# MLP tail reworked: second-bank-first order in layers 1 and 2, layer 3 moved inside the next tile's layer 1, and a column-shaped output stored tile by tile

A Trainium2 kernel in raw Bass, reviewed for correctness before it was run.

## The reference

~~~python
import numpy as np
import jax
import jax.numpy as jnp
def _softmax(x, axis=-1):
    return jax.nn.softmax(x, axis=axis)
def _gelu(x):
    return jax.nn.gelu(x, approximate=True)
def _silu(x):
    return jax.nn.silu(x)
def _sigmoid(x):
    return jax.nn.sigmoid(x)
def _layernorm(x, axis=-1, eps=1e-05):
    m = jnp.mean(x, axis=axis, keepdims=True)
    v = jnp.var(x, axis=axis, keepdims=True)
    return (x - m) / jnp.sqrt(v + eps)
def _scatter_add(tgt, idx, src, axis=0):
    return tgt.at[idx].add(src)
def _segment_sum(src, seg, n):
    return jax.ops.segment_sum(src, seg, n)
kernel_name = 'mk_dlrm_tower_d1_rec_r8_c0591b'
def setup_inputs(seed: int=0):
    np.random.seed(seed)
    _w = jnp.asarray
    def _rec_inputs():
        import jax
        import jax.numpy as jnp
        _tk = jax.random.key(seed)
        ids = jnp.stack([jax.random.randint(jax.random.fold_in(_tk, 200 + f), (512,), 0, v, jnp.int32) for f, v in enumerate([125000, 1000, 1000, 12500, 1000, 1000, 12500, 1250, 12500, 12500, 12500, 1000, 1250, 1000, 1000, 12500, 1000, 12500, 1250, 12500, 12500, 1250, 1000, 1000, 1000, 1000])], axis=1)
        tbl_0 = 0.05 * jax.random.normal(jax.random.fold_in(_tk, 500 + 0), (125000, 128), jnp.float32)
        tbl_1 = 0.05 * jax.random.normal(jax.random.fold_in(_tk, 500 + 1), (1000, 128), jnp.float32)
        tbl_2 = 0.05 * jax.random.normal(jax.random.fold_in(_tk, 500 + 2), (1000, 128), jnp.float32)
        tbl_3 = 0.05 * jax.random.normal(jax.random.fold_in(_tk, 500 + 3), (12500, 128), jnp.float32)
        tbl_4 = 0.05 * jax.random.normal(jax.random.fold_in(_tk, 500 + 4), (1000, 128), jnp.float32)
        tbl_5 = 0.05 * jax.random.normal(jax.random.fold_in(_tk, 500 + 5), (1000, 128), jnp.float32)
        tbl_6 = 0.05 * jax.random.normal(jax.random.fold_in(_tk, 500 + 6), (12500, 128), jnp.float32)
        tbl_7 = 0.05 * jax.random.normal(jax.random.fold_in(_tk, 500 + 7), (1250, 128), jnp.float32)
        tbl_8 = 0.05 * jax.random.normal(jax.random.fold_in(_tk, 500 + 8), (12500, 128), jnp.float32)
        tbl_9 = 0.05 * jax.random.normal(jax.random.fold_in(_tk, 500 + 9), (12500, 128), jnp.float32)
        tbl_10 = 0.05 * jax.random.normal(jax.random.fold_in(_tk, 500 + 10), (12500, 128), jnp.float32)
        tbl_11 = 0.05 * jax.random.normal(jax.random.fold_in(_tk, 500 + 11), (1000, 128), jnp.float32)
        tbl_12 = 0.05 * jax.random.normal(jax.random.fold_in(_tk, 500 + 12), (1250, 128), jnp.float32)
        tbl_13 = 0.05 * jax.random.normal(jax.random.fold_in(_tk, 500 + 13), (1000, 128), jnp.float32)
        tbl_14 = 0.05 * jax.random.normal(jax.random.fold_in(_tk, 500 + 14), (1000, 128), jnp.float32)
        tbl_15 = 0.05 * jax.random.normal(jax.random.fold_in(_tk, 500 + 15), (12500, 128), jnp.float32)
        tbl_16 = 0.05 * jax.random.normal(jax.random.fold_in(_tk, 500 + 16), (1000, 128), jnp.float32)
        tbl_17 = 0.05 * jax.random.normal(jax.random.fold_in(_tk, 500 + 17), (12500, 128), jnp.float32)
        tbl_18 = 0.05 * jax.random.normal(jax.random.fold_in(_tk, 500 + 18), (1250, 128), jnp.float32)
        tbl_19 = 0.05 * jax.random.normal(jax.random.fold_in(_tk, 500 + 19), (12500, 128), jnp.float32)
        tbl_20 = 0.05 * jax.random.normal(jax.random.fold_in(_tk, 500 + 20), (12500, 128), jnp.float32)
        tbl_21 = 0.05 * jax.random.normal(jax.random.fold_in(_tk, 500 + 21), (1250, 128), jnp.float32)
        tbl_22 = 0.05 * jax.random.normal(jax.random.fold_in(_tk, 500 + 22), (1000, 128), jnp.float32)
        tbl_23 = 0.05 * jax.random.normal(jax.random.fold_in(_tk, 500 + 23), (1000, 128), jnp.float32)
        tbl_24 = 0.05 * jax.random.normal(jax.random.fold_in(_tk, 500 + 24), (1000, 128), jnp.float32)
        tbl_25 = 0.05 * jax.random.normal(jax.random.fold_in(_tk, 500 + 25), (1000, 128), jnp.float32)
        _rk = jax.random.fold_in(_tk, 7)
        r_bottom_output = -0.000520686 + 1.00062 * jax.random.normal(jax.random.fold_in(_rk, 101), (512, 128), jnp.float32)
        W_top1 = 0.0456912 * jax.random.normal(jax.random.fold_in(_tk, 801), (479, 512), jnp.float32)
        W_top2 = 0.0441942 * jax.random.normal(jax.random.fold_in(_tk, 802), (512, 256), jnp.float32)
        W_top3 = 0.0625 * jax.random.normal(jax.random.fold_in(_tk, 803), (256, 1), jnp.float32)
        b_top1 = jnp.zeros((512,), jnp.float32)
        b_top2 = jnp.zeros((256,), jnp.float32)
        return (r_bottom_output, ids, tbl_0, tbl_1, tbl_2, tbl_3, tbl_4, tbl_5, tbl_6, tbl_7, tbl_8, tbl_9, tbl_10, tbl_11, tbl_12, tbl_13, tbl_14, tbl_15, tbl_16, tbl_17, tbl_18, tbl_19, tbl_20, tbl_21, tbl_22, tbl_23, tbl_24, tbl_25, W_top1, b_top1, W_top2, b_top2, W_top3)
    r_bottom_output, ids, tbl_0, tbl_1, tbl_2, tbl_3, tbl_4, tbl_5, tbl_6, tbl_7, tbl_8, tbl_9, tbl_10, tbl_11, tbl_12, tbl_13, tbl_14, tbl_15, tbl_16, tbl_17, tbl_18, tbl_19, tbl_20, tbl_21, tbl_22, tbl_23, tbl_24, tbl_25, W_top1, b_top1, W_top2, b_top2, W_top3 = _rec_inputs()
    def _L0_rec_setup():
        import jax, jax.numpy as jnp
        import numpy as np
        NUM_FEATURES = 27
        _TRIU_I, _TRIU_J = np.triu_indices(NUM_FEATURES, k=1)
        key = jax.random.key(seed)
        k1, k2 = jax.random.split(key)
        bottom_output = jax.random.normal(k1, (2048, 128), dtype=jnp.float32)
        embeddings = jax.random.normal(k2, (2048, 26, 128), dtype=jnp.float32)
        return {'bottom_output': bottom_output, 'embeddings': embeddings}
    _L0_rec_all = _L0_rec_setup()
    _L0_rec_in = {k: v for k, v in _L0_rec_all.items() if k in ()}
    del _L0_rec_all
    return {'r_bottom_output': r_bottom_output, 'ids': ids, 'tbl_0': tbl_0, 'tbl_1': tbl_1, 'tbl_2': tbl_2, 'tbl_3': tbl_3, 'tbl_4': tbl_4, 'tbl_5': tbl_5, 'tbl_6': tbl_6, 'tbl_7': tbl_7, 'tbl_8': tbl_8, 'tbl_9': tbl_9, 'tbl_10': tbl_10, 'tbl_11': tbl_11, 'tbl_12': tbl_12, 'tbl_13': tbl_13, 'tbl_14': tbl_14, 'tbl_15': tbl_15, 'tbl_16': tbl_16, 'tbl_17': tbl_17, 'tbl_18': tbl_18, 'tbl_19': tbl_19, 'tbl_20': tbl_20, 'tbl_21': tbl_21, 'tbl_22': tbl_22, 'tbl_23': tbl_23, 'tbl_24': tbl_24, 'tbl_25': tbl_25, 'W_top1': W_top1, 'b_top1': b_top1, 'W_top2': W_top2, 'b_top2': b_top2, 'W_top3': W_top3}
def reference(r_bottom_output, ids, tbl_0, tbl_1, tbl_2, tbl_3, tbl_4, tbl_5, tbl_6, tbl_7, tbl_8, tbl_9, tbl_10, tbl_11, tbl_12, tbl_13, tbl_14, tbl_15, tbl_16, tbl_17, tbl_18, tbl_19, tbl_20, tbl_21, tbl_22, tbl_23, tbl_24, tbl_25, W_top1, b_top1, W_top2, b_top2, W_top3):
    import jax
    import jax.numpy as jnp
    def _L0_rec_ref(bottom_output, embeddings):
        import jax, jax.numpy as jnp
        import numpy as np
        NUM_FEATURES = 27
        _TRIU_I, _TRIU_J = np.triu_indices(NUM_FEATURES, k=1)
        all_emb = jnp.concatenate([bottom_output[:, None, :], embeddings], axis=1)
        gram = jnp.einsum('bfd,bgd->bfg', all_emb, all_emb)
        return gram[:, _TRIU_I, _TRIU_J]
    e = jnp.stack([tbl_0[ids[:, 0]], tbl_1[ids[:, 1]], tbl_2[ids[:, 2]], tbl_3[ids[:, 3]], tbl_4[ids[:, 4]], tbl_5[ids[:, 5]], tbl_6[ids[:, 6]], tbl_7[ids[:, 7]], tbl_8[ids[:, 8]], tbl_9[ids[:, 9]], tbl_10[ids[:, 10]], tbl_11[ids[:, 11]], tbl_12[ids[:, 12]], tbl_13[ids[:, 13]], tbl_14[ids[:, 14]], tbl_15[ids[:, 15]], tbl_16[ids[:, 16]], tbl_17[ids[:, 17]], tbl_18[ids[:, 18]], tbl_19[ids[:, 19]], tbl_20[ids[:, 20]], tbl_21[ids[:, 21]], tbl_22[ids[:, 22]], tbl_23[ids[:, 23]], tbl_24[ids[:, 24]], tbl_25[ids[:, 25]]], axis=1)
    z = _L0_rec_ref(r_bottom_output, e)
    z = z.reshape(z.shape[0], -1)
    h = jnp.concatenate([z, r_bottom_output], axis=1)
    h = jnp.maximum(h @ W_top1 + b_top1, 0.0)
    h = jnp.maximum(h @ W_top2 + b_top2, 0.0)
    y = h @ W_top3
    return y
_drawn_inputs = setup_inputs
def setup_inputs(seed=0):
    import zlib
    import numpy as np
    out = dict(_drawn_inputs(seed))
    spreads = {'b_top1': (0.0, 0.1), 'b_top2': (0.0, 0.1)}
    factors = {}
    for name, (base, spread) in spreads.items():
        noise = np.random.default_rng([zlib.crc32(name.encode()), seed]).standard_normal(out[name].shape)
        drawn = base * np.exp(spread * noise) if base else spread * noise
        out[name] = jnp.asarray(drawn.astype(out[name].dtype))
    for name, factor in factors.items():
        out[name] = (out[name] * factor).astype(out[name].dtype)
    return out
~~~

## The kernel before

This version passed the check below.

~~~python
import concourse.bass as bass
from concourse import mybir
from contextlib import ExitStack
BATCH, DIM, TABLES = 512, 128, 26
FEATURES = TABLES + 1
SLOTS = 32
TILE = 128
TILES = BATCH // TILE
HID1, HID2 = 512, 256
TURN = 4
STRIPS = 4
STRIP_ITEMS = TILE // STRIPS
BANDS = (FEATURES - 1) // 2
FIRSTS_PER_CHUNK = 9
CHUNKS = FEATURES // FIRSTS_PER_CHUNK
CHUNK_ROWS = FIRSTS_PER_CHUNK * BANDS
BIAS_ROW = CHUNK_ROWS
SMALL = [1, 2, 4, 5, 11, 13, 14, 16, 22, 23, 24, 25]
BIG = [7, 12]
BIG_COUPLES = [2]
PICKED = SMALL[:4] + BIG + SMALL[4:]
PICKS = len(PICKED)
COUPLES = PICKS // 2
GATHERED = [f for f in range(TABLES) if f not in PICKED]
ORDER = PICKED + GATHERED
SMALL_ROWS, BIG_ROWS = 1000, 1250
RPP, BIG_RPP = -(-SMALL_ROWS // 128), -(-BIG_ROWS // 128)
RAWS = 3
WARM_UP = 14
HALF = RPP // 2
FIRST_G = 1 + PICKS
TURNS = [list(range(i, min(i + TURN, FEATURES))) for i in range(FIRST_G, FEATURES, TURN)]
NT = len(TURNS)
def rpp(i):
    return BIG_RPP if i // 2 in BIG_COUPLES else RPP
def places(i):
    half = rpp(i) // 2
    return list(range(half, rpp(i))) + list(range(1, half)) + [0]
def dve_onehots(j):
    return sum((2 if k == 0 else 1) * (rpp(2 * k) - 1) for k in range(j))
def act_onehots(j):
    return sum(2 if k == 0 else 1 for k in range(j))
AFTER_PICK = {2: [(0, 0)], 3: [(0, 1)], 4: [(0, 2)], 6: [(1, 0)], 7: [(1, 1)], 8: [(1, 2)], 10: [(2, 0)], 11: [(2, 1)],
              13: [(2, 2)]}
TAIL_TURNS = [(3, 0), ("z", 0), (3, 1), ("z", 1), (3, 2), ("z", 2), ("z", 3)]
TURN_ORDER = [rows for i in range(PICKS) for rows in AFTER_PICK.get(i, [])] + TAIL_TURNS
PLACE = {what: n for n, what in enumerate(TURN_ORDER)}
BY_ACT = [n < len(TURN_ORDER) - len(TAIL_TURNS) for n in range(len(TURN_ORDER))]
COPIES = [BY_ACT[:n + 1].count(BY_ACT[n]) for n in range(len(TURN_ORDER))]
def dlrm_tower(nc, bottom_turned, ids, picked_ids, picked, tables, w1, w2, b2, w3, out):
    f32, f32r, i32 = mybir.dt.float32, mybir.dt.float32r, mybir.dt.int32
    ALU, ACT = mybir.AluOpType, mybir.ActivationFunctionType
    with ExitStack() as ctx:
        def sb(name, shape, dt=f32):
            return ctx.enter_context(nc.sbuf_tensor(name, shape, dt))
        def ps(name, shape):
            return ctx.enter_context(nc.psum_tensor(name, shape, f32))
        def sem(name):
            return ctx.enter_context(nc.semaphore(name))
        ids_all = sb("ids_all", [128, TILES, TABLES], i32)
        ids_wide = [sb(f"ids_wide{i}", [128, 2, BATCH], i32) for i in range(2)]
        row_int = sb("row_int", [128, RPP + BIG_RPP], i32)
        row_of = sb("row_of", [128, RPP + BIG_RPP])
        minus_row = sb("minus_row", [128, RPP + BIG_RPP])
        distance = sb("distance", [128, 2, BATCH])
        table_raw = [sb(f"table_raw{i}", [128, BIG_RPP, DIM]) for i in range(RAWS)]
        table_hi = [sb(f"table_hi{i}", [128, BIG_RPP, DIM], f32r) for i in range(2)]
        table_lo = [sb(f"table_lo{i}", [128, BIG_RPP, DIM], f32r) for i in range(2)]
        onehot = [sb(f"onehot{i}", [128, RPP, 2, BATCH], f32r) for i in range(2)]
        bottom_t = sb("bottom_t", [128, BATCH])
        rows = [sb(f"rows{i}", [128, FEATURES - FIRST_G, DIM]) for i in range(2)]
        features = sb("features", [128, BATCH // 2, FEATURES, 2])
        grams = sb("grams", [128, FEATURES - 1 + BANDS, SLOTS])
        bands = [sb(f"bands{i}", [128, CHUNKS, CHUNK_ROWS]) for i in range(2)]
        pairs = [sb(f"pairs{i}", [128, CHUNKS, TILE]) for i in range(2)]
        ident = sb("ident", [128, 128])
        with nc.sbuf_tensor("onehot_far", [128, BIG_RPP - RPP, 2, BATCH], f32r) as onehot_far:
            pass
        w1_sb = sb("w1_sb", [128, CHUNKS + 1, HID1])
        w2_sb = sb("w2_sb", [128, HID1 // 128, HID2])
        b2_sb = sb("b2_sb", [128, HID2 // 128])
        w3_sb = sb("w3_sb", [128, HID2 // 128])
        h1 = sb("h1", [128, HID1 // 128, TILE])
        h2 = sb("h2", [128, HID2 // 128, TILE])
        y_sb = distance[0:1, 0, :]
        turn_ps = [ps(f"turn_ps{i}", [128, TURN, TILE]) for i in range(2)]
        prod_ps = [ps(f"prod_ps{i}", [128, STRIP_ITEMS, SLOTS]) for i in range(2)]
        mlp_ps = [ps(f"mlp_ps{i}", [128, 4, TILE]) for i in range(2)]
        pick_ps = mlp_ps
        def first_row(i):
            return RPP if rpp(i) > RPP else 0
        def onehot_of(i, c):
            if c < RPP:
                return onehot[i // 2 % 2][:, c, :, :]
            return onehot_far[:, c - RPP, :, :]
        ids_in = sem("ids_in")
        first_wide_in = sem("first_wide_in")
        wide_in = [sem(f"wide_in{i}") for i in range(2)]
        first_half_in = sem("first_half_in")
        first_hi_ready = sem("first_hi_ready")
        first_lo_ready = sem("first_lo_ready")
        table_in = [sem(f"table_in{i}") for i in range(RAWS)]
        bottom_in = sem("bottom_in")
        w1_in = sem("w1_in")
        mlp_in = sem("mlp_in")
        rows_in = [[sem(f"rows_in{i}_{g}") for g in range(NT)] for i in range(2)]
        ident_zero = sem("ident_zero")
        ident_ready = sem("ident_ready")
        row_int_ready = sem("row_int_ready")
        row_of_ready = sem("row_of_ready")
        minus_row_ready = sem("minus_row_ready")
        distance_ready = sem("distance_ready")
        onehot_act = sem("onehot_act")
        hi_ready = sem("hi_ready")
        lo_ready = sem("lo_ready")
        onehot_ready = sem("onehot_ready")
        picked_done = sem("picked_done")
        picks_ready = sem("picks_ready")
        fills_ready = sem("fills_ready")
        warm_ready = sem("warm_ready")
        bottom_ready = sem("bottom_ready")
        turned = sem("turned")
        turn_dve = sem("turn_dve")
        turn_act = sem("turn_act")
        prods_done = sem("prods_done")
        grams_ready = sem("grams_ready")
        bands_ready = sem("bands_ready")
        h1_done = sem("h1_done")
        h1_ready = sem("h1_ready")
        h2_done = sem("h2_done")
        h2_ready = sem("h2_ready")
        y_done = sem("y_done")
        y_ready = sem("y_ready")
        out_done = sem("out_done")
        block = ctx.enter_context(nc.Block())
        @block.sync
        def _(sp):
            sp.dma_start(ids_all[:], ids).then_inc(ids_in, 16)
            sp.dma_start(table_raw[0][:, HALF:RPP, :], picked[0][:, HALF:RPP, :]).then_inc(first_half_in, 16)
            sp.dma_start(table_raw[0][:, 0:HALF, :], picked[0][:, 0:HALF, :]).then_inc(table_in[0], 16)
            sp.dma_start(ids_wide[0][:, 1, :], picked_ids[0][1].partition_broadcast(128)).then_inc(wide_in[0], 16)
            for i in range(1, PICKS):
                if i % 2 == 1 and i + 1 < PICKS:
                    j = (i + 1) // 2
                    if j >= 2:
                        sp.wait_ge(onehot_ready, dve_onehots(j - 1))
                        sp.wait_ge(distance_ready, act_onehots(j - 1))
                    sp.dma_start(ids_wide[j % 2][:], picked_ids[j].partition_broadcast(128)).then_inc(wide_in[j % 2], 16)
                if i >= RAWS:
                    sp.wait_ge(lo_ready, i - RAWS + 1)
                    sp.wait_ge(hi_ready, i - RAWS + 1)
                sp.dma_start(table_raw[i % RAWS][:, 0:rpp(i), :], picked[i]).then_inc(table_in[i % RAWS], 16)
                if i == 2:
                    sp.dma_start(bottom_t[:], bottom_turned).then_inc(bottom_in, 16)
            sp.wait_ge(picked_done, 2 * BIG_COUPLES[-1] + 2)
            for c in range(CHUNKS + 1):
                sp.dma_start(w1_sb[:, c, :], w1[128 * c:128 * c + 128, :]).then_inc(w1_in, 16)
            sp.dma_start(w2_sb[:], w2.rearrange("(c p) n -> p c n", p=128)).then_inc(mlp_in, 16)
            sp.dma_start(b2_sb[:], b2).then_inc(mlp_in, 16)
            sp.dma_start(w3_sb[:], w3).then_inc(mlp_in, 16)
            sp.wait_ge(y_ready, TILES)
            sp.dma_start(out.rearrange("b n -> n b"), y_sb).then_inc(out_done, 16)
            sp.wait_ge(out_done, 16)
        @block.gpsimd
        def _(pool):
            nc.gpsimd.iota(row_int[:, 0:RPP], pattern=[[1, RPP]], base=0, channel_multiplier=RPP
                           ).then_inc(row_int_ready, 1)
            nc.gpsimd.iota(row_int[:, RPP:], pattern=[[1, BIG_RPP]], base=0, channel_multiplier=BIG_RPP
                           ).then_inc(row_int_ready, 1)
            nc.gpsimd.memset(ident[:], 0.0).then_inc(ident_zero, 1)
            pool.wait_ge(ident_zero, 1)
            nc.gpsimd.affine_select(out=ident[:], in_=ident[:], compare_op=ALU.not_equal, fill=1.0, base=0,
                                    pattern=[[-1, 128]], channel_multiplier=1).then_inc(ident_ready, 1)
            pool.wait_ge(ids_in, 16)
            for t in range(TILES):
                for g, turn in enumerate(TURNS):
                    if t >= 2:
                        pool.wait_ge(turned, PLACE[(t - 2, g)] + 1)
                    for slot in turn:
                        table = ORDER[slot - 1]
                        nc.gpsimd.indirect_dma_start(
                            out=rows[t % 2][:, slot - FIRST_G, :], out_offset=None, in_=tables[table],
                            in_offset=bass.IndirectOffsetOnAxis(ap=ids_all[:, t, table:table + 1], axis=0),
                        ).then_inc(rows_in[t % 2][g], 16)
        def copy_turned(engine_copy, n):
            what, part = TURN_ORDER[n]
            if what == "z":
                return engine_copy(pairs[part % 2][0:CHUNK_ROWS, :, :], turn_ps[n % 2][0:CHUNK_ROWS, 0:CHUNKS, :])
            slots = TURNS[part]
            dst = features[:, bass.ts(what, TILE // 2), slots[0]:slots[-1] + 1, :].rearrange("p b f i -> p f b i")
            return engine_copy(dst, turn_ps[n % 2][:, 0:len(slots), :].rearrange("p f (b i) -> p f b i", i=2))
        @block.vector
        def _(dve):
            def low_half(i, begin, end):
                return nc.vector.tensor_tensor(table_lo[i % 2][:, begin:end, :], table_raw[i % RAWS][:, begin:end, :],
                                               table_hi[i % 2][:, begin:end, :].bitcast(f32), ALU.subtract)
            def pick_operands(i):
                j = i // 2
                if i == 0:
                    dve.wait_ge(first_wide_in, 16)
                elif i == 1 or i % 2 == 0:
                    dve.wait_ge(wide_in[j % 2], 16 * (j // 2 + 1))
                if i % 2 == 0 and j >= 2:
                    dve.wait_ge(picked_done, 2 * (j - 1))
                for c in places(i)[:-1]:
                    row = row_of[:, first_row(i) + c:first_row(i) + c + 1]
                    if j == 0:
                        nc.vector.tensor_scalar(onehot[0][:, c, i, :], ids_wide[0][:, i, :], row,
                                                None, ALU.is_equal).then_inc(onehot_ready, 1)
                    elif i % 2 == 0:
                        nc.vector.tensor_scalar(onehot_of(i, c), ids_wide[j % 2][:], row,
                                                None, ALU.is_equal).then_inc(onehot_ready, 1)
                if i == 0:
                    dve.wait_ge(first_half_in, 16)
                    dve.wait_ge(first_hi_ready, 1)
                    low_half(0, HALF, RPP).then_inc(first_lo_ready, 1)
                dve.wait_ge(table_in[i % RAWS], 16 * (i // RAWS + 1))
                dve.wait_ge(hi_ready, i + 1)
                if i >= 2:
                    dve.wait_ge(picked_done, i - 1)
                low_half(i, 0, HALF if i == 0 else rpp(i)).then_inc(lo_ready, 1)
            def turn_out(n):
                dve.wait_ge(turned, n + 1)
                copy_turned(nc.vector.tensor_copy, n).then_inc(turn_dve, 1)
            def grams_out(t):
                dve.wait_ge(prods_done, t + 1)
                by_second = prod_ps[t % 2][:].rearrange("p m c -> p c m")
                if t >= 1:
                    dve.wait_ge(bands_ready, 2 * t)
                nc.vector.transpose(grams[:, 0:FEATURES - 1, :], by_second[:, 1:FEATURES, :]
                                    ).then_inc(grams_ready, 1)
                nc.vector.transpose(grams[:, FEATURES - 1:, :], by_second[:, 0:BANDS, :]
                                    ).then_inc(grams_ready, 1)
            nc.vector.memset(h1[:, 0, :], 0.0).then_inc(warm_ready, 1)
            dve.wait_ge(row_int_ready, 2)
            nc.vector.tensor_copy(row_of[:], row_int[:]).then_inc(row_of_ready, 1)
            for i in range(2):
                nc.vector.memset(pairs[i][96:128, :, :], 1.0).then_inc(fills_ready, 1)
                nc.vector.memset(prod_ps[i][:], 0.0).then_inc(fills_ready, 1)
            dve.wait_ge(row_of_ready, 1)
            for i in range(PICKS):
                pick_operands(i)
            dve.wait_ge(fills_ready, 4)
            grams_out(0)
            turn_out(PLACE[(3, 0)])
            turn_out(PLACE[("z", 0)])
            grams_out(1)
            turn_out(PLACE[(3, 1)])
            turn_out(PLACE[("z", 1)])
            grams_out(2)
            turn_out(PLACE[(3, 2)])
            turn_out(PLACE[("z", 2)])
            grams_out(3)
            turn_out(PLACE[("z", 3)])
        @block.scalar
        def _(act):
            def table_high(i):
                j = i // 2
                minus = minus_row[:, first_row(i):first_row(i) + 1]
                if i == 0:
                    act.wait_ge(first_wide_in, 16)
                elif i == 1 or i % 2 == 0:
                    act.wait_ge(wide_in[j % 2], 16 * (j // 2 + 1))
                if i % 2 == 0 and j >= 1:
                    act.wait_ge(onehot_act, act_onehots(j))
                if j == 0:
                    nc.scalar.activation(distance[:, i, :], ids_wide[0][:, i, :], ACT.Abs, bias=minus
                                         ).then_inc(distance_ready, 1)
                elif i % 2 == 0:
                    nc.scalar.activation(distance[:], ids_wide[j % 2][:], ACT.Abs, bias=minus
                                         ).then_inc(distance_ready, 1)
                if i == 0:
                    act.wait_ge(first_half_in, 16)
                    nc.scalar.copy(table_hi[0][:, HALF:RPP, :], table_raw[0][:, HALF:RPP, :]
                                   ).then_inc(first_hi_ready, 1)
                act.wait_ge(table_in[i % RAWS], 16 * (i // RAWS + 1))
                if i >= 2:
                    act.wait_ge(picked_done, i - 1)
                end = HALF if i == 0 else rpp(i)
                nc.scalar.copy(table_hi[i % 2][:, 0:end, :], table_raw[i % RAWS][:, 0:end, :]).then_inc(hi_ready, 1)
                if j == 0:
                    act.wait_ge(distance_ready, i + 1)
                    nc.scalar.activation(onehot[0][:, 0, i, :], distance[:, i, :], ACT.Relu, bias=1.0, scale=-4.0
                                         ).then_inc(onehot_act, 1)
                elif i % 2 == 0:
                    act.wait_ge(distance_ready, act_onehots(j + 1))
                    if j >= 2:
                        act.wait_ge(picked_done, 2 * (j - 1))
                    nc.scalar.activation(onehot[j % 2][:, 0, :, :], distance[:], ACT.Relu, bias=1.0, scale=-4.0
                                         ).then_inc(onehot_act, 1)
            def pick_out(i):
                act.wait_ge(picked_done, i + 1)
                nc.scalar.copy(features[:, :, 1 + i, :],
                               pick_ps[i % 2][:].rearrange("p a (b i) -> p (a b) i", i=2)
                               ).then_inc(picks_ready, 1)
            def turn_out(n):
                act.wait_ge(turned, n + 1)
                copy_turned(nc.scalar.copy, n).then_inc(turn_act, 1)
            def bands_out(t):
                gram = grams[:]
                for half, (begin, end) in enumerate(((0, 1), (1, CHUNKS))):
                    act.wait_ge(grams_ready, 2 * t + half + 1)
                    band = bass.AP(gram.tensor, gram.offset + (SLOTS + 1) * FIRSTS_PER_CHUNK * begin,
                                   [gram.ap[0], [SLOTS + 1, FIRSTS_PER_CHUNK * (end - begin)], [SLOTS, BANDS]])
                    nc.scalar.copy(bands[t % 2][:, begin:end, :].rearrange("p q (f d) -> p (q f) d", d=BANDS), band
                                   ).then_inc(bands_ready, 1)
            def h1_out(t, bank):
                act.wait_ge(h1_done, 2 * t + bank + 1)
                nc.scalar.activation(h1[:, 2 * bank:2 * bank + 2, :], mlp_ps[bank][:, 0:2, :], ACT.Relu
                                     ).then_inc(h1_ready, 1)
            def h2_out(t, bank):
                act.wait_ge(h2_done, 2 * t + bank + 1)
                nc.scalar.activation(h2[:, bank, :], mlp_ps[bank][:, 2, :], ACT.Relu, bias=b2_sb[:, bank:bank + 1]
                                     ).then_inc(h2_ready, 1)
            def y_out(t):
                act.wait_ge(y_done, t + 1)
                nc.scalar.copy(y_sb[:, bass.ts(t, TILE)], mlp_ps[0][0:1, 3, :]).then_inc(y_ready, 1)
            act.dma_start(ids_wide[0][:, 0, :], picked_ids[0][0].partition_broadcast(128)).then_inc(first_wide_in, 16)
            act.wait_ge(row_int_ready, 2)
            nc.scalar.activation(minus_row[:], row_int[:], ACT.Copy, scale=-1.0).then_inc(minus_row_ready, 1)
            act.wait_ge(minus_row_ready, 1)
            for i in range(PICKS + 2):
                if i < PICKS:
                    table_high(i)
                if i == 3:
                    act.wait_ge(bottom_in, 16)
                    nc.scalar.copy(features[:, :, 0, :], bottom_t[:].rearrange("p (b i) -> p b i", i=2)).then_inc(bottom_ready, 1)
                for rows_of in AFTER_PICK.get(i - 2, []):
                    turn_out(PLACE[rows_of])
                if 1 <= i <= PICKS:
                    pick_out(i - 1)
            act.wait_ge(fills_ready, 4)
            act.wait_ge(mlp_in, 48)
            act.wait_ge(onehot_act, act_onehots(COUPLES))
            bands_out(0)
            bands_out(1)
            h1_out(0, 0)
            h1_out(0, 1)
            h2_out(0, 0)
            h2_out(0, 1)
            y_out(0)
            bands_out(2)
            h1_out(1, 0)
            h1_out(1, 1)
            h2_out(1, 0)
            h2_out(1, 1)
            y_out(1)
            bands_out(3)
            h1_out(2, 0)
            h1_out(2, 1)
            h2_out(2, 0)
            h2_out(2, 1)
            y_out(2)
            h1_out(3, 0)
            h1_out(3, 1)
            h2_out(3, 0)
            h2_out(3, 1)
            y_out(3)
        @block.tensor
        def _(pe):
            def pick(i):
                if i == 0:
                    pe.wait_ge(first_hi_ready, 1)
                else:
                    pe.wait_ge(hi_ready, i + 1)
                if i >= 2:
                    pe.wait_ge(picks_ready, i - 1)
                acc = pick_ps[i % 2][:].rearrange("p a b -> p (a b)")
                for n, c in enumerate(places(i)):
                    if i == 0 and n == HALF:
                        pe.wait_ge(hi_ready, 1)
                    before = dve_onehots(i // 2) + (RPP - 1 if i == 1 else 0)
                    if c == 0:
                        pe.wait_ge(onehot_act, i + 1 if i < 2 else act_onehots(i // 2 + 1))
                    elif i % 2 == 0 or i == 1:
                        pe.wait_ge(onehot_ready, before + n + 1)
                    nc.tensor.matmul(acc, table_hi[i % 2][:, c, :], onehot_of(i, c)[:, i % 2, :],
                                     start=(n == 0), stop=False)
                if i == 0:
                    pe.wait_ge(first_lo_ready, 1)
                else:
                    pe.wait_ge(lo_ready, i + 1)
                for n, c in enumerate(places(i)):
                    if i == 0 and n == HALF:
                        pe.wait_ge(lo_ready, 1)
                    last = nc.tensor.matmul(acc, table_lo[i % 2][:, c, :], onehot_of(i, c)[:, i % 2, :],
                                            start=False, stop=(n == rpp(i) - 1))
                last.then_inc(picked_done, 1)
            def copied(n):
                pe.wait_ge(turn_act if BY_ACT[n] else turn_dve, COPIES[n])
            def turn_bank_free(n):
                if n >= 2:
                    copied(n - 2)
            def turn(t, g):
                n = PLACE[(t, g)]
                pe.wait_ge(rows_in[t % 2][g], 16 * len(TURNS[g]) * (t // 2 + 1))
                turn_bank_free(n)
                for i, slot in enumerate(TURNS[g]):
                    last = nc.tensor.transpose(turn_ps[n % 2][:, i, :], rows[t % 2][:, slot - FIRST_G, :], ident[:])
                last.then_inc(turned, 1)
            def products(t, half):
                if half == 0:
                    for g in range(NT):
                        copied(PLACE[(t, g)])
                    if t >= 2:
                        pe.wait_ge(grams_ready, 2 * (t - 1))
                for m in range(STRIP_ITEMS // 2 * half, STRIP_ITEMS // 2 * (half + 1)):
                    for s in range(STRIPS):
                        b = TILE * t + STRIP_ITEMS * s + m
                        item = features[:, b // 2, :, b % 2]
                        last = nc.tensor.matmul(prod_ps[t % 2][32 * s:32 * s + FEATURES, m, 0:FEATURES],
                                                item, item, start=True, stop=True)
                if half == 1:
                    last.then_inc(prods_done, 1)
            def pairs_turn(t):
                n = PLACE[("z", t)]
                turn_bank_free(n)
                for q in range(CHUNKS):
                    if q < 2:
                        pe.wait_ge(bands_ready, 2 * t + q + 1)
                    last = nc.tensor.transpose(turn_ps[n % 2][0:CHUNK_ROWS, q, :], bands[t % 2][:, q, :], ident[:])
                last.then_inc(turned, 1)
            def layer1_units(t, n, c, start, stop):
                rhs = bottom_t[:, bass.ts(t, TILE)] if c == CHUNKS else pairs[t % 2][:, c, :]
                return nc.tensor.matmul(mlp_ps[n // 2][:, n % 2, :], w1_sb[:, c, 128 * n:128 * n + 128], rhs,
                                        start=start, stop=stop, skip_group_check=True)
            def layer1(t):
                for n in (2, 3, 0, 1):
                    if n == 0 and t >= 1:
                        pe.wait_ge(y_ready, t)
                    layer1_units(t, n, CHUNKS, n % 2 == 0, False)
                copied(PLACE[("z", t)])
                for n in range(4):
                    for c in range(CHUNKS):
                        last = layer1_units(t, n, c, False, c == CHUNKS - 1)
                    if n % 2 == 1:
                        last.then_inc(h1_done, 1)
            def layer2(t):
                for m in range(2):
                    for c in range(4):
                        if m == 0 and c % 2 == 0:
                            pe.wait_ge(h1_ready, 2 * t + c // 2 + 1)
                        last = nc.tensor.matmul(mlp_ps[m][:, 2, :], w2_sb[:, c, 128 * m:128 * m + 128], h1[:, c, :],
                                                start=(c == 0), stop=(c == 3))
                    last.then_inc(h2_done, 1)
            def layer3(t):
                for m in range(2):
                    pe.wait_ge(h2_ready, 2 * t + m + 1)
                    last = nc.tensor.matmul(mlp_ps[0][0:1, 3, :], w3_sb[:, m:m + 1], h2[:, m, :],
                                            start=(m == 0), stop=(m == 1))
                last.then_inc(y_done, 1)
            pe.wait_ge(warm_ready, 1)
            for _ in range(WARM_UP):
                nc.tensor.matmul(turn_ps[0][:, 0, :], h1[:, 0, :], h1[:, 0, :], start=True, stop=True)
            for i in range(PICKS):
                pick(i)
                for rows_of in AFTER_PICK.get(i, []):
                    if rows_of == (0, 0):
                        pe.wait_ge(ident_ready, 1)
                    turn(*rows_of)
            pe.wait_ge(fills_ready, 4)
            pe.wait_ge(bottom_ready, 1)
            pe.wait_ge(picks_ready, PICKS)
            products(0, 0)
            products(0, 1)
            turn(3, 0)
            products(1, 0)
            pairs_turn(0)
            products(1, 1)
            turn(3, 1)
            pe.wait_ge(w1_in, 16 * (CHUNKS + 1))
            pe.wait_ge(mlp_in, 48)
            layer1(0)
            products(2, 0)
            pairs_turn(1)
            layer2(0)
            layer3(0)
            products(2, 1)
            turn(3, 2)
            layer1(1)
            products(3, 0)
            pairs_turn(2)
            layer2(1)
            layer3(1)
            products(3, 1)
            layer1(2)
            pairs_turn(3)
            layer2(2)
            layer3(2)
            layer1(3)
            layer2(3)
            layer3(3)
_GATHERED = [f"tbl_{f}" for f in GATHERED]
def kernel(**inputs):
    import numpy as _np
    import concourse.bacc as _bacc
    from concourse import mybir as _mybir
    from concourse.bass_utils import run_bass_kernel_spmd as _run
    arrays = {n: _np.ascontiguousarray(inputs[n]) for n in ["W_top2"] + _GATHERED}
    arrays["bottom_turned"] = _np.ascontiguousarray(_np.asarray(inputs["r_bottom_output"]).T)
    for n in ("b_top2", "W_top3"):
        arrays[n] = _np.ascontiguousarray(_np.asarray(inputs[n]).reshape(HID2 // 128, 128).T)
    ids = _np.asarray(inputs["ids"])
    arrays["picked_ids"] = _np.ascontiguousarray(ids[:, PICKED].T).reshape(COUPLES, 2, BATCH)
    small = _np.zeros((len(SMALL), 128 * RPP, DIM), _np.float32)
    for i, f in enumerate(SMALL):
        small[i, :SMALL_ROWS] = _np.asarray(inputs[f"tbl_{f}"])
    arrays["picked_small"] = small.reshape(len(SMALL), 128, RPP, DIM)
    big = _np.zeros((len(BIG), 128 * BIG_RPP, DIM), _np.float32)
    for i, f in enumerate(BIG):
        big[i, :BIG_ROWS] = _np.asarray(inputs[f"tbl_{f}"])
    arrays["picked_big"] = big.reshape(len(BIG), 128, BIG_RPP, DIM)
    arrays["ids"] = _np.ascontiguousarray(ids.reshape(TILES, TILE, TABLES).transpose(1, 0, 2))
    w = _np.asarray(inputs["W_top1"])
    w1 = _np.zeros(((CHUNKS + 1) * 128, HID1), w.dtype)
    pair_row = _np.zeros((FEATURES, FEATURES), _np.int64)
    first, second = _np.triu_indices(FEATURES, k=1)
    pair_row[first, second] = pair_row[second, first] = _np.arange(len(first))
    feature = _np.array([0] + [1 + f for f in ORDER])
    one = _np.repeat(_np.arange(FEATURES), BANDS)
    other = (one + 1 + _np.tile(_np.arange(BANDS), FEATURES)) % FEATURES
    for q in range(CHUNKS):
        part = slice(CHUNK_ROWS * q, CHUNK_ROWS * (q + 1))
        w1[128 * q:128 * q + CHUNK_ROWS] = w[pair_row[feature[one[part]], feature[other[part]]]]
    w1[BIAS_ROW] = _np.asarray(inputs["b_top1"])
    w1[128 * CHUNKS:] = w[len(first):]
    arrays["W_top1"] = w1
    nc = _bacc.Bacc("TRN2", target_bir_lowering=False, num_devices=1)
    ap = {n: nc.dram_tensor(f"in_{n}_dram", a.shape, _mybir.dt.from_np(a.dtype), kind="ExternalInput").ap()
          for n, a in arrays.items()}
    out = nc.dram_tensor("out_0_dram", (BATCH, 1), _mybir.dt.float32, kind="ExternalOutput").ap()
    dlrm_tower(nc, ap["bottom_turned"], ap["ids"], ap["picked_ids"],
               [ap["picked_big"][BIG.index(f)] if f in BIG else ap["picked_small"][SMALL.index(f)] for f in PICKED],
               {f: ap[f"tbl_{f}"] for f in GATHERED}, ap["W_top1"], ap["W_top2"],
               ap["b_top2"], ap["W_top3"], out)
    r = _run(nc, [{f"in_{n}_dram": a for n, a in arrays.items()}], core_ids=[0])
    return r.results[0]["out_0_dram"]
~~~

## The change

The change shortens the serial tail of the three-layer MLP. Layer 1 finishes the bank of hidden blocks 2 and 3 first, so ScalarE can evacuate it while TensorE fills the other bank, and layer 2 consumes the blocks in that same order. Layer 3 of one tile is issued inside layer 1 of the next, where its wait for `h2` is covered by matmuls that need nothing from it. The final product now has `h2` stationary and one moving column, so each tile's result is a [128, 1] column that is copied and stored as soon as it is ready.

~~~diff
--- before.py
+++ after.py
@@ -81,9 +81,9 @@
         b2_sb = sb("b2_sb", [128, HID2 // 128])
         w3_sb = sb("w3_sb", [128, HID2 // 128])
         h1 = sb("h1", [128, HID1 // 128, TILE])
         h2 = sb("h2", [128, HID2 // 128, TILE])
-        y_sb = distance[0:1, 0, :]
+        y_sb = sb("y_sb", [128, TILES])
         turn_ps = [ps(f"turn_ps{i}", [128, TURN, TILE]) for i in range(2)]
         prod_ps = [ps(f"prod_ps{i}", [128, STRIP_ITEMS, SLOTS]) for i in range(2)]
         mlp_ps = [ps(f"mlp_ps{i}", [128, 4, TILE]) for i in range(2)]
         pick_ps = mlp_ps
@@ -157,11 +157,12 @@
                 sp.dma_start(w1_sb[:, c, :], w1[128 * c:128 * c + 128, :]).then_inc(w1_in, 16)
             sp.dma_start(w2_sb[:], w2.rearrange("(c p) n -> p c n", p=128)).then_inc(mlp_in, 16)
             sp.dma_start(b2_sb[:], b2).then_inc(mlp_in, 16)
             sp.dma_start(w3_sb[:], w3).then_inc(mlp_in, 16)
-            sp.wait_ge(y_ready, TILES)
-            sp.dma_start(out.rearrange("b n -> n b"), y_sb).then_inc(out_done, 16)
-            sp.wait_ge(out_done, 16)
+            for t in range(TILES):
+                sp.wait_ge(y_ready, t + 1)
+                sp.dma_start(out[bass.ts(t, TILE), :], y_sb[:, t:t + 1]).then_inc(out_done, 16)
+            sp.wait_ge(out_done, 16 * TILES)
         @block.gpsimd
         def _(pool):
             nc.gpsimd.iota(row_int[:, 0:RPP], pattern=[[1, RPP]], base=0, channel_multiplier=RPP
                            ).then_inc(row_int_ready, 1)
@@ -304,18 +305,18 @@
                                    [gram.ap[0], [SLOTS + 1, FIRSTS_PER_CHUNK * (end - begin)], [SLOTS, BANDS]])
                     nc.scalar.copy(bands[t % 2][:, begin:end, :].rearrange("p q (f d) -> p (q f) d", d=BANDS), band
                                    ).then_inc(bands_ready, 1)
             def h1_out(t, bank):
-                act.wait_ge(h1_done, 2 * t + bank + 1)
+                act.wait_ge(h1_done, 2 * t + (1 - bank) + 1)
                 nc.scalar.activation(h1[:, 2 * bank:2 * bank + 2, :], mlp_ps[bank][:, 0:2, :], ACT.Relu
                                      ).then_inc(h1_ready, 1)
             def h2_out(t, bank):
                 act.wait_ge(h2_done, 2 * t + bank + 1)
                 nc.scalar.activation(h2[:, bank, :], mlp_ps[bank][:, 2, :], ACT.Relu, bias=b2_sb[:, bank:bank + 1]
                                      ).then_inc(h2_ready, 1)
             def y_out(t):
                 act.wait_ge(y_done, t + 1)
-                nc.scalar.copy(y_sb[:, bass.ts(t, TILE)], mlp_ps[0][0:1, 3, :]).then_inc(y_ready, 1)
+                nc.scalar.copy(y_sb[:, t:t + 1], mlp_ps[0][:, 3, 0:1]).then_inc(y_ready, 1)
             act.dma_start(ids_wide[0][:, 0, :], picked_ids[0][0].partition_broadcast(128)).then_inc(first_wide_in, 16)
             act.wait_ge(row_int_ready, 2)
             nc.scalar.activation(minus_row[:], row_int[:], ACT.Copy, scale=-1.0).then_inc(minus_row_ready, 1)
             act.wait_ge(minus_row_ready, 1)
@@ -333,27 +334,27 @@
             act.wait_ge(mlp_in, 48)
             act.wait_ge(onehot_act, act_onehots(COUPLES))
             bands_out(0)
             bands_out(1)
+            h1_out(0, 1)
             h1_out(0, 0)
-            h1_out(0, 1)
             h2_out(0, 0)
             h2_out(0, 1)
             y_out(0)
             bands_out(2)
+            h1_out(1, 1)
             h1_out(1, 0)
-            h1_out(1, 1)
             h2_out(1, 0)
             h2_out(1, 1)
             y_out(1)
             bands_out(3)
+            h1_out(2, 1)
             h1_out(2, 0)
-            h1_out(2, 1)
             h2_out(2, 0)
             h2_out(2, 1)
             y_out(2)
+            h1_out(3, 1)
             h1_out(3, 0)
-            h1_out(3, 1)
             h2_out(3, 0)
             h2_out(3, 1)
             y_out(3)
         @block.tensor
@@ -424,30 +425,33 @@
                 rhs = bottom_t[:, bass.ts(t, TILE)] if c == CHUNKS else pairs[t % 2][:, c, :]
                 return nc.tensor.matmul(mlp_ps[n // 2][:, n % 2, :], w1_sb[:, c, 128 * n:128 * n + 128], rhs,
                                         start=start, stop=stop, skip_group_check=True)
             def layer1(t):
-                for n in (2, 3, 0, 1):
-                    if n == 0 and t >= 1:
+                for bank in (1, 0):
+                    if bank == 0 and t >= 1:
                         pe.wait_ge(y_ready, t)
-                    layer1_units(t, n, CHUNKS, n % 2 == 0, False)
-                copied(PLACE[("z", t)])
-                for n in range(4):
-                    for c in range(CHUNKS):
-                        last = layer1_units(t, n, c, False, c == CHUNKS - 1)
-                    if n % 2 == 1:
-                        last.then_inc(h1_done, 1)
+                    for n in (2 * bank, 2 * bank + 1):
+                        layer1_units(t, n, CHUNKS, n % 2 == 0, False)
+                    if bank == 1 and t >= 1:
+                        layer3(t - 1)
+                    if bank == 1:
+                        copied(PLACE[("z", t)])
+                    for n in (2 * bank, 2 * bank + 1):
+                        for c in range(CHUNKS):
+                            last = layer1_units(t, n, c, False, c == CHUNKS - 1)
+                    last.then_inc(h1_done, 1)
             def layer2(t):
                 for m in range(2):
-                    for c in range(4):
-                        if m == 0 and c % 2 == 0:
-                            pe.wait_ge(h1_ready, 2 * t + c // 2 + 1)
+                    for n, c in enumerate((2, 3, 0, 1)):
+                        if m == 0 and n % 2 == 0:
+                            pe.wait_ge(h1_ready, 2 * t + n // 2 + 1)
                         last = nc.tensor.matmul(mlp_ps[m][:, 2, :], w2_sb[:, c, 128 * m:128 * m + 128], h1[:, c, :],
-                                                start=(c == 0), stop=(c == 3))
+                                                start=(n == 0), stop=(n == 3))
                     last.then_inc(h2_done, 1)
             def layer3(t):
                 for m in range(2):
                     pe.wait_ge(h2_ready, 2 * t + m + 1)
-                    last = nc.tensor.matmul(mlp_ps[0][0:1, 3, :], w3_sb[:, m:m + 1], h2[:, m, :],
+                    last = nc.tensor.matmul(mlp_ps[0][:, 3, 0:1], h2[:, m, :], w3_sb[:, m:m + 1],
                                             start=(m == 0), stop=(m == 1))
                 last.then_inc(y_done, 1)
             pe.wait_ge(warm_ready, 1)
             for _ in range(WARM_UP):
@@ -473,21 +477,18 @@
             layer1(0)
             products(2, 0)
             pairs_turn(1)
             layer2(0)
-            layer3(0)
             products(2, 1)
             turn(3, 2)
             layer1(1)
             products(3, 0)
             pairs_turn(2)
             layer2(1)
-            layer3(1)
             products(3, 1)
             layer1(2)
             pairs_turn(3)
             layer2(2)
-            layer3(2)
             layer1(3)
             layer2(3)
             layer3(3)
 _GATHERED = [f"tbl_{f}" for f in GATHERED]
~~~

## The check

The check is the build for the chip, then a run in the instruction-level simulator with its race detector on. The run must end, and the outputs must be finite and agree with the reference within bounds. The ways it can end:

A. it passes
B. a data race: two accesses to the same memory (SBUF, PSUM or DRAM) that nothing orders, a PSUM bank conflict among them
C. a semaphore race: a wait that different increments can meet, or an increment or clear that is not ordered with a wait and can change what the wait sees
D. deadlock or hang: instructions wait on each other for ever, whether the build finds the cycle, the simulator stops, or the run times out
E. NaN or inf turns up in an output or on the way
F. wrong values: finite, but they differ from the reference by more than the check allows
G. a read of memory that was never written or still holds another tile's data, or an access out of bounds
H. the build refuses the kernel: no space, an operand or instruction that the hardware rules do not allow, or a check of the builder such as low-precision accumulation
I. the chip stops the program with an error

## The review, before the run

**Banks.** `mlp_ps[i]` is [128, 4, 128] fp32, which is 2 KiB per partition and so exactly one PSUM bank. Bank 0 holds layer 1 blocks 0 and 1, layer 2 `m=0` and y. Bank 1 holds blocks 2 and 3 and layer 2 `m=1`. The Trainium skill's PSUM page says that a TensorE write and a ScalarE read of one bank and quadrant collide even at different columns, so ordering must hold per bank.

**Layer 2 against `h1_out(t, 0)`: least trusted.**
- Layer 1 now signals bank 1 as `h1_done` = 2t+1 and bank 0 as 2t+2. `h1_out` waits on `2 * t + (1 - bank) + 1`, which matches.
- ScalarE runs `h1_out(t, 1)` and then `h1_out(t, 0)`, so `h1_ready` = 2t+1 means only that bank 1 has been read.
- Layer 2 takes c in `(2, 3, 0, 1)`. For `m == 0` its first wait is `h1_ready` ≥ 2t+1, then c=2 and c=3 write `mlp_ps[0][:, 2, :]`. The wait for 2t+2 comes only before c=0.
- Nothing therefore orders those two matmuls after ScalarE's read of `mlp_ps[0][:, 0:2, :]`. The old order 0, 1, 2, 3 made the first wait prove that bank 0 had been evacuated.
- At t=3 `layer2(3)` directly follows `layer1(3)`. `h1_ready` is probably already 7 while TensorE finishes bank 0. The last bank 0 matmul then releases ScalarE's read of bank 0 just as TensorE begins writing it.

**Layer 1 against `h2_out(t-1, 1)`.**
- Formerly `layer3(t-1)` preceded `layer1(t)`, and its waits on `h2_ready` up to 2t proved that bank 1 had been read.
- Now `layer1(t)` issues both bank 1 bottom-output matmuls before `layer3(t - 1)`. They write `mlp_ps[1]` while `h2_out(t-1, 1)` may be reading `mlp_ps[1][:, 2, :]`.
- For t=1, the waits in between are `rows_in` and the copy of turn 11. Neither follows `h2_out(0, 1)`.
- For t=3, `layer1(3)` follows `layer2(2)` with no wait at all.

Neither conflict shares bytes. `start=True` clears written-bits and leaves data, so the arithmetic would come out right if the overlap were ignored. The fault is one of bank ordering.

**Checked and found safe.**
- Accumulation: `layer3(t-1)` clears bank 0's bits before layer 1 opens a group there. Block 0 starts bank 0 only after `y_ready` ≥ t, and block 1 then finds clear bits and overwrites.
- `layer3` writes bank 0 only after `h2_ready` 2t+1 (for its own t), so `h2_out(t, 0)` has read it.
- Layer 2 `m=1` writes bank 1 after both `h1_ready` waits.
- `h1` reuse: `h1_out(t+1, ·)` waits for an `h1_done` issued after `layer2(t)`. `h2` reuse: `layer2(t+1)` follows `layer3(t)` in TensorE order.
- Deadlock: `layer3(0)` inside `layer1(1)` needs `h2_out(0, ·)`, which needs only `layer2(0)`. `y_out(0)` then frees `bands_out(2)` for `pairs_turn(2)`. Copy z1 comes before `grams_out(2)` on VectorE, so no cycle forms. Tiles 2 and 3 follow the same pattern.
- Counts: `h1_done` 8, `h2_done` 8, `y_done` 4, `y_ready` 4. The four output DMAs add 64 to `out_done`, and SP waits for 64.
- Output: `h2[:, m, :]` stationary with `w3_sb[:, m:m + 1]` moving gives [128, 1], item by partition, matching `out[bass.ts(t, TILE), :]`. Each y column is written before its DMA, and later copies touch other columns.
- SBUF: the named tensors total about 210.7 kB per partition of about 212,800 usable bytes. `y_sb` adds 16 bytes.
- Numerics: the same fp32 sums, with layer 2's terms in another order.

The remaining doubt is whether the detector judges PSUM by bank or only by bytes. The old code's wait on `y_ready` before block 0, whose bytes are disjoint from y, suggests the bank rule is being observed.

Chances: A 0.16, B 0.76, C 0.02, D 0.01, E 0.01, F 0.01, G 0.01, H 0.01, I 0.01.

Forecast: B.

## The result

The version failed with a data race.

~~~text
PsumBankConflict: PSUM bank conflict (core 0): PE WRITE(mlp_ps0) and the earlier Activation READ(mlp_ps0) both use PSUM bank 6, partitions 0-31, and nothing orders them: the earlier instruction is Activation instruction #63 and engine PE is only synchronized with Activation instructions through #62. Two engines may not access one 2048-byte PSUM bank within the same 32-partition quadrant at the same time, reads included and whether or not their bytes overlap (here partitions 0-127 on Activation and 0-127 on PE): the bank is one single-ported RAM per partition and the hardware does not arbitrate. On trn2 the NEFF runs to completion and NRT reports TRAINIUM_NC_ERROR_TYPE_PSUM_COLLISION (NRT_EXEC_COMPLETED_WITH_ERR, code 1004), a colliding read can return corrupted data and a colliding Activation or DVE write is mostly dropped; measured for every pairing of a PE write, an Activation read or write and a DVE read or write in one block, clean across quadrants and across banks. Order the two with a semaphore wait, or put them on different banks. (neuron-cc's scheduler fences such pairs, in a pass concourse does not run; Tile serializes the accesses to each PSUM bank.)
Prior Instruction I-606 : ACT Activation wait:S[h1_done]>=2 out=[dt.float32@h1_set:[[512, 128], [1, 256]]] in=[dt.float32@mlp_ps0_set:[[512, 128], [1, 256]], 0, 1, 0] func=ActivationFunctionType.Relu  update:S[h1_ready]++1
Current Instruction I-1444 :  PE Matmult wait:S[h1_ready]>=1 out=[dt.float32@mlp_ps0_set+256:[[512, 128], [1, 128]]] in=[dt.float32@h1_set+256:[[512, 128], [1, 128]], dt.float32@w2_sb_set+512:[[1024, 128], [1, 128]]] start_tensor_calc=True stop_tensor_calc=False tile_size=(128, 128) tile_position=(0, 0) 
~~~

## The repair

A later version passed the same check. Against the failing version:

~~~diff
--- before.py
+++ after.py
@@ -310,7 +310,7 @@
                 nc.scalar.activation(h1[:, 2 * bank:2 * bank + 2, :], mlp_ps[bank][:, 0:2, :], ACT.Relu
                                      ).then_inc(h1_ready, 1)
             def h2_out(t, bank):
-                act.wait_ge(h2_done, 2 * t + bank + 1)
+                act.wait_ge(h2_done, 2 * t + (1 - bank) + 1)
                 nc.scalar.activation(h2[:, bank, :], mlp_ps[bank][:, 2, :], ACT.Relu, bias=b2_sb[:, bank:bank + 1]
                                      ).then_inc(h2_ready, 1)
             def y_out(t):
@@ -337,25 +337,25 @@
             bands_out(1)
             h1_out(0, 1)
             h1_out(0, 0)
+            h2_out(0, 1)
             h2_out(0, 0)
-            h2_out(0, 1)
             y_out(0)
             bands_out(2)
             h1_out(1, 1)
             h1_out(1, 0)
+            h2_out(1, 1)
             h2_out(1, 0)
-            h2_out(1, 1)
             y_out(1)
             bands_out(3)
             h1_out(2, 1)
             h1_out(2, 0)
+            h2_out(2, 1)
             h2_out(2, 0)
-            h2_out(2, 1)
             y_out(2)
             h1_out(3, 1)
             h1_out(3, 0)
+            h2_out(3, 1)
             h2_out(3, 0)
-            h2_out(3, 1)
             y_out(3)
         @block.tensor
         def _(pe):
@@ -427,7 +427,9 @@
                                         start=start, stop=stop, skip_group_check=True)
             def layer1(t):
                 for bank in (1, 0):
-                    if bank == 0 and t >= 1:
+                    if t >= 1 and bank == 1:
+                        pe.wait_ge(h2_ready, 2 * t - 1)
+                    elif t >= 1:
                         pe.wait_ge(y_ready, t)
                     for n in (2 * bank, 2 * bank + 1):
                         layer1_units(t, n, CHUNKS, n % 2 == 0, False)
@@ -440,16 +442,16 @@
                             last = layer1_units(t, n, c, False, c == CHUNKS - 1)
                     last.then_inc(h1_done, 1)
             def layer2(t):
-                for m in range(2):
+                for m in (1, 0):
                     for n, c in enumerate((2, 3, 0, 1)):
-                        if m == 0 and n % 2 == 0:
+                        if m == 1 and n % 2 == 0:
                             pe.wait_ge(h1_ready, 2 * t + n // 2 + 1)
                         last = nc.tensor.matmul(mlp_ps[m][:, 2, :], w2_sb[:, c, 128 * m:128 * m + 128], h1[:, c, :],
                                                 start=(n == 0), stop=(n == 3))
                     last.then_inc(h2_done, 1)
             def layer3(t):
+                pe.wait_ge(h2_ready, 2 * t + 2)
                 for m in range(2):
-                    pe.wait_ge(h2_ready, 2 * t + m + 1)
                     last = nc.tensor.matmul(mlp_ps[0][:, 3, 0:1], h2[:, m, :], w3_sb[:, m:m + 1],
                                             start=(m == 0), stop=(m == 1))
                 last.then_inc(y_done, 1)
~~~

## Which parts matter

Each of these was run through the same check:

- the repair without its part at lines 313 to 313 (from `act.wait_ge(h2_done, 2 * t + bank + 1)`) of the failing version: passed the check
- the repair without its part at lines 357 to 358 (from `h2_out(3, 0)`) of the failing version: passed the check
- only the part of the repair at lines 443 to 452 (from `for m in range(2):`) of the failing version: failed with a data race ("PsumBankConflict: PSUM bank conflict (core 0): Activation READ(mlp_ps0) and the earlier PE WRITE(mlp_ps0) both use PSUM bank 6, partitions 0-31, and nothing orders them: the earlier instruction is PE instruction #637 and engine Activation is only synchronized with PE instructions through #636. Two engines may not access one 2048-byte PSUM bank within the same 32-partition quadrant at the same time, reads included and whether or not their bytes overlap (here partitions 0-127 on PE and 0-127 on Activation): the bank is one single-ported RAM per partition a")
- only the part of the repair at lines 313 to 313 (from `act.wait_ge(h2_done, 2 * t + bank + 1)`) of the failing version: failed with a data race, as before
- only the part of the repair at lines 340 to 341 (from `h2_out(0, 0)`) of the failing version: failed with a data race, as before
- only the part of the repair at lines 346 to 353 (from `h2_out(1, 0)`) of the failing version: failed with a data race, as before

## Why

**The fault.** `mlp_ps[0]` is one PSUM bank, bank 6 in the message. It holds layer 1 blocks 0 and 1 as well as the layer 2 output for `m == 0`.

The change made ScalarE run `h1_out(t, 1)` before `h1_out(t, 0)`. A value of 2t+1 on `h1_ready` therefore proves only that bank 1 has been read. Layer 2 still began with `m == 0`, which writes bank 0, and its first wait was `pe.wait_ge(h1_ready, 2 * t + n // 2 + 1)` with n = 0.

**How the message arises.**
- The earlier instruction waits for `h1_done` >= 2, reads 256 columns of `mlp_ps0` and writes `h1` from column 0. That is `h1_out(0, 0)`, since 2·0 + (1 − 0) + 1 = 2.
- The current instruction waits for `h1_ready` >= 1. It reads `h1` at +256 and `w2_sb` at +512, and writes `mlp_ps0` at +256. That is layer 2 of tile 0 with m = 0 and c = 2.
- `h1_ready` >= 1 is met by `h1_out(0, 1)`, the ScalarE instruction just before. This fits "only synchronized with Activation instructions through #62" when the read is #63.
- The columns are disjoint, but the bank and quadrants are shared, so the detector objects.

**What cures it.** The repair runs layer 2 with `for m in (1, 0):` and puts both `h1_ready` waits under `m == 1`. At 2t+1 TensorE writes only bank 1, which has been read. At 2t+2, still inside m = 1, bank 0 has been read too, so `m == 0` follows safely. This is real ordering and does not merely silence the check.

**What must go with it.** Swapping m makes `h2_done` = 2t+1 mean bank 1. The run with only lines 443 to 452 failed the other way round: ScalarE read `mlp_ps0` after an unordered TensorE write. By the code, `h2_out(t, 0)` still waited for 2t+1, which the m = 1 group now satisfies.

Either a changed wait or a changed ScalarE order deals with that particular read. The repair does both, and the run without line 313 passed. With bank 1 first, the old wait makes `h2_out(t, 1)` wait for 2t+2, which is stricter and covers both banks. Line 313 is therefore not needed for correctness once the order is swapped for all four tiles.

The swap for tile 3 at lines 357 to 358 is not needed while line 313 is changed. Its removal alone passed, and no later `layer1` reuses bank 1.

In `layer3`, the single wait for 2t+2 follows from the swapped order. At 2t+1 only `h2[:, 1, :]` is ready, and bank 0 has not been proven read.

**The second gap.** The added `pe.wait_ge(h2_ready, 2 * t - 1)` orders `layer1(t)`'s bank 1 writes after `h2_out(t-1, 1)`. The change had moved `layer3(t - 1)`, whose waits used to do this, behind the first two of those writes. The tool's report is of an earlier conflict, so it says nothing of this one.

By the code, the swaps for tiles 0 to 2 serve this wait. Unswapped, 2t−1 would be met by `h2_out(t-1, 0)`.

**Not settled.** The repair without the `layer1` wait, without the swaps for tiles 0 to 2, or without the `layer3` wait: not run. The swap for tile 0 alone, the swaps for tiles 1 and 2 alone, and line 313 alone failed as before, because layer 2 was unchanged. The swap for tile 3 alone was not run.

The column-shaped `y_sb`, the four output DMAs and the `h1_out` order stand unchanged in the passing version and had no part in the conflict beyond what `h1_ready` came to mean.

## On a chip

It can do harm on a chip. The Trainium skill's PSUM page says that a TensorE write and a ScalarE read of one bank and quadrant raise a collision error even at disjoint columns, and that the colliding read mostly gets wrong data, which here would corrupt `h1`. Whether the two accesses would meet in time in this kernel was not run.

## The review in hindsight

The forecast was right, for the right place. The deciding step was to restate what the counter means after the reorder: "`h1_ready` = 2t+1 means only that bank 1 has been read". The review then set that against layer 2's first destination, `mlp_ps[0][:, 2, :]`.

The review illustrated the conflict at t=3, where little work separates layer 1 from layer 2. The tool reported tile 0. The detector asks for an ordering and not for a likely overlap, so the first trip already qualifies.

The review left open whether PSUM is judged by bank or by bytes. The message settles that with "whether or not their bytes overlap".

Its second finding, `layer1(t)` writing bank 1 beside `h2_out(t-1, 1)`, was not reported by any run. The repair adds a wait at exactly that place, which supports the finding without proving it.

## What to carry to other kernels

When the order of evacuations behind a counting semaphore is swapped, write down again what each count proves, and check every waiter against the PSUM bank it writes next as well as the data it reads. When a call that contains waits is moved, list the later writes that relied on those waits. Disjoint columns do not help, since two engines on one bank and quadrant need an order. If the producer's order changes too, the consumer's waits and order must be checked again, as the run with only lines 443 to 452 shows.
